# A change to a kernel

A Trainium2 kernel in raw Bass. Each change is traced through the code before it is run; then its result is given, and at the end why.

## The inputs

From the reference program:

~~~python
kernel_name = 'mk_flamingo_gated_d1_seqx_r2_28b499'
~~~

The reference program's inputs, by name, type and shape:

~~~text
x: float32 [8, 512, 512]
ctx_768: float32 [8, 77, 384]
mask_BxS2_bf1: bool [8, 77]
g_xattn: float32 [1]
g_ffn: float32 [1]
L0_xattn_g_norm: float32 [512]
L0_xattn_null_kv: float32 [2, 64]
L0_xattn_Wq: float32 [512, 1024]
L0_xattn_Wkv: float32 [384, 2048]
L0_xattn_Wout: float32 [1024, 512]
L0_xattn_g_out: float32 [512]
L0_ffn_W: float32 [8, 512, 512]
L0_ffn_b: float32 [8, 512]
L0_ffn_logits: float32 [8]
L0_ffn_u: float32 [8]
~~~

## The kernel

This version passes the check below. Parts that the changes do not touch are left out, as marked.

~~~python
from contextlib import ExitStack
import concourse.bass as bass
from concourse import mybir
F32 = mybir.dt.float32
F32R = mybir.dt.float32r
U32 = mybir.dt.uint32
U8 = mybir.dt.uint8
ALU = mybir.AluOpType
ACT = mybir.ActivationFunctionType
AX = mybir.AxisListType
P = 128
EPS = 1e-5
MASKED = 3.0e38
DH = 64
def flamingo_program(nc, x, ctx_t, mask, g_xattn, g_ffn, g_norm, null_kv, w_q, w_kv, w_out, g_out,
                     ffn_w, ffn_b, ffn_logits, ffn_u, out):
    B, N, D = x.shape
    C, BJ = ctx_t.shape
    J = BJ // B
    JN = J + 1
    INNER = w_q.shape[1]
    E = ffn_w.shape[0]
    TT = N // P
    DC = D // P
    CC = C // P
    NU = INNER // P
    HALF = NU // 2
    W2 = 2 * JN
    JH = BJ // 2
    VT = (BJ + P - 1) // P
# ... lines 31 to 34 left out
    def sb(name, shape, dt=F32):
        return stack.enter_context(nc.sbuf_tensor(name, shape, dt))
    def sem(name):
        return stack.enter_context(nc.semaphore(name))
    k_dram = nc.dram_tensor("k_dram", (2, INNER, BJ), F32, kind="Internal").ap()
    v_dram = nc.dram_tensor("v_dram", (BJ, INNER), F32, kind="Internal").ap()
    with stack:
        ps = stack.enter_context(nc.psum_tensor("ps", [P, 8, 512], F32))
        SCORE, WORK = 4, 5
        wq_hi = sb("wq_hi", [P, DC, INNER], F32R)
        wq_lo = sb("wq_lo", [P, DC, INNER], F32R)
        xt_hi = sb("xt_hi", [P, 2, DC, N], F32R)
        xt_lo = sb("xt_lo", [P, 2, DC, N], F32R)
        k_bd = sb("k_bd", [P, 2, NU, W2], F32R)
        v_sb = sb("v_sb", [JN, INNER])
        xin = sb("xin", [P, TT, D])
        stage = sb("stage", [P, 3, 1024])
# ... lines 52 to 60 left out
        route = sb("route", [1, 10, 8])
        route_i = sb("route_i", [1, 8], U32)
        x_stat = sb("x_stat", [P, TT, 6])
        x_mv = sb("x_mv", [P, TT, 2])
        x_var = sb("x_var", [P, TT])
        x_rstd = sb("x_rstd", [P, TT])
        y_stat = sb("y_stat", [P, TT, 6])
        y_mv = sb("y_mv", [P, TT, 2])
        y_var = sb("y_var", [P, TT])
        y_rstd = sb("y_rstd", [P, TT])
        z_stat = sb("z_stat", [P, TT, 6])
        z_mv = sb("z_mv", [P, TT, 2])
        z_var = sb("z_var", [P, TT])
        z_rstd = sb("z_rstd", [P, TT])
        z_nmr = sb("z_nmr", [P, TT])
        s_top = sb("s_top", [P, 2 * TT])
        s_sum = sb("s_sum", [P, 2 * TT])
        s_rcp = sb("s_rcp", [P, 2 * TT])
        early = ExitStack()
        with early:
            def esb(name, shape, dt=F32):
                return early.enter_context(nc.sbuf_tensor(name, shape, dt))
            wkv_hi = esb("wkv_hi", [P, 2, CC, INNER], F32R)
            wkv_lo = esb("wkv_lo", [P, 2, CC, INNER], F32R)
            ctx_in = esb("ctx_in", [P, CC, BJ])
            k_st = esb("k_st", [P, 3, 2, BJ], F32R)
            v_st = esb("v_st", [P, 2, INNER])
            ctx_hi = esb("ctx_hi", [P, CC, BJ], F32R)
            ctx_lo = esb("ctx_lo", [P, CC, BJ], F32R)
        wo_hi = sb("wo_hi", [P, NU, D], F32R)
        wo_lo = sb("wo_lo", [P, NU, D], F32R)
        wf_hi = sb("wf_hi", [P, DC, D], F32R)
        wf_lo = sb("wf_lo", [P, DC, D], F32R)
        q_hi = sb("q_hi", [P, N], F32R)
        q_lo = sb("q_lo", [P, N], F32R)
        prob = sb("prob", [P, 2, 2 * TT, JN])
        p_t = sb("p_t", [JN, 2, N])
        o_hi = sb("o_hi", [P, N], F32R)
        o_lo = sb("o_lo", [P, N], F32R)
        zn = sb("zn", [P, 2, D])
        row = sb("row", [P, TT, D])
        zt_hi = sb("zt_hi", [P, 2, DC, P], F32R)
        zt_lo = sb("zt_lo", [P, 2, DC, P], F32R)
        x_res = sb("x_res", [P, TT, D])
        mask_u8 = sb("mask_u8", [P, B * J], U8)
        s_ctx_in = [sem(f"s_ctx_in{c}") for c in range(CC)]
        s_gn_in = sem("s_gn_in")
        s_const_in = sem("s_const_in")
# ... lines 109 to 132 left out
        s_k_hi = sem("s_k_hi")
        s_k_lo = sem("s_k_lo")
        s_v_mm = sem("s_v_mm")
        s_v_act = sem("s_v_act")
        s_v_dve = sem("s_v_dve")
        s_kz = sem("s_kz")
        s_null_hi = sem("s_null_hi")
# ... lines 140 to 163 left out
        s_o_lo = sem("s_o_lo")
        s_xt_lo = sem("s_xt_lo")
        s_x_bn = sem("s_x_bn")
        s_x_mv = sem("s_x_mv")
# ... lines 168 to 174 left out
        s_z_mv = sem("s_z_mv")
        s_z_var = sem("s_z_var")
        s_z_nmr = sem("s_z_nmr")
        s_zt_lo = sem("s_zt_lo")
        s_res = sem("s_res")
        s_sub = sem("s_sub")
        s_prob = sem("s_prob")
        s_x_rstd = sem("s_x_rstd")
        s_xn = sem("s_xn")
        s_y_rstd = sem("s_y_rstd")
        s_z_rstd = sem("s_z_rstd")
        s_x1b = sem("s_x1b")
        chunks = [w_kv[c * P:(c + 1) * P, h * INNER:(h + 1) * INNER] for h in range(2) for c in range(CC)]
        chunks += [w_q[c * P:(c + 1) * P, :] for c in range(DC)]
        chunks += [w_out[2 * c * P:2 * (c + 1) * P, :].rearrange("(a p) d -> p a d", p=P) for c in range(NU // 2)]
        W_K, W_V, W_Q, W_O = 0, CC, 2 * CC, 2 * CC + DC
        W_F = W_O + NU // 2
        W_END = W_F + DC // 2
        def stage_of(n):
            s = stage[:, n % 3, :]
            return s if n < W_O else s.rearrange("p (a d) -> p a d", a=2)
        def parts_of(n):
            if n < W_Q:
                return wkv_hi[:, n // CC, n % CC, :], wkv_lo[:, n // CC, n % CC, :], None
            if n < W_O:
                c = n - W_Q
                return wq_hi[:, c, :], wq_lo[:, c, :], gn[:, c:c + 1]
            if n < W_F:
                c = 2 * (n - W_O)
                return wo_hi[:, c:c + 2, :], wo_lo[:, c:c + 2, :], None
            c = 2 * (n - W_F)
            return wf_hi[:, c:c + 2, :], wf_lo[:, c:c + 2, :], tanh_g[:, 1:2]
        EARLY_V = 2
        KEY_SPLITS = {7: CC + 2, 9: W_Q, 12: W_Q + 1}
        RING_SPLITS = {0: W_Q + 2, 3: W_Q + 3}
        def value_rows(n):
            return n // 2, min(P, BJ - n // 2 * P)
        def when(engine, semaphore, count):
            if not isinstance(count, int) or count > 0:
                engine.wait_ge(semaphore, count)
        def splits_in(b, u):
            if isinstance(b, int) and b == 0:
                return {1: [W_O], 3: [W_O + 1], 4: [W_O + 2], 5: [W_O + 3], 6: [W_F], 7: [W_F + 1]}.get(u, [])
            return []
        def run(engine, slot):
            for u in range(NU):
                slot(0, u)
            with engine.Fori(1, B - 1) as b:
                for u in range(NU):
                    slot(b, u)
            for u in range(NU):
                slot(B - 1, u)
            for u in range(3):
                slot(B, u)
        def has(b):
            if isinstance(b, int):
                return b < B, b + 1 < B, 0 < b < B
            return True, True, True
        def unit_back(b, u, lag):
            there = not isinstance(b, int) or 0 <= NU * b + u - lag < NU * B
            return there, (u - lag) % NU
        X_STATS_A, X_STATS_B = {0: [0], 1: [2]}, {0: [1], 1: [3]}
        X_NORM_A, X_NORM_B = {1: [0], 2: [2, 3]}, {1: [1]}
        X_TURN_5, X_TURN_7 = {1: [0], 3: [3]}, {1: [1], 2: [2]}
        ring = [("v", n) for n in range(4)] + [("x", 0), ("v", 4), ("x", 1), ("v", 5), ("x", 2), ("x", 3)]
        V_LATE = {0: (6, 7), 1: (8, 9)}
        assert 2 * VT == 10
        psum_scores = ps[:, SCORE, 0:2 * W2].rearrange("p (g j) -> p g j", j=JN)
        block = stack.enter_context(nc.Block())
        @block.sync
        def _(sp):
            def load_stage(n, src):
                if n >= 3:
                    sp.wait_ge(s_w_lo, n - 2)
                sp.dma_start(stage_of(n), src).then_inc(s_stage_in[n % 3], 16)
            def load_keys(b, h):
                for part in range(2):
                    for e in range(2):
                        src = k_dram[part, h * HALF * P:(h + 1) * HALF * P, bass.ds(b * J, J)]
                        src = src.rearrange("(u e d) j -> e d u j", u=HALF, e=2)[e]
                        dst = k_bd[DH * e:DH * (e + 1), part, h * HALF:(h + 1) * HALF, JN * e:JN * e + J]
                        sp.dma_start(dst.bitcast(F32), src).then_inc(s_k_in[h], 16)
            def load_values(b, h):
                cols = slice(h * HALF * P, (h + 1) * HALF * P)
                sp.dma_start(v_sb[0:J, cols], v_dram[bass.ds(b * J, J), cols]).then_inc(s_v_in[h], 16)
            def load_x(b, t):
                sp.dma_start(xin[:, t, :], x_tok[bass.ds(b * N + t * P, P), :]).then_inc(s_x_in[t], 16)
            for c in range(CC):
                sp.dma_start(ctx_in[:, c, :], ctx_t[c * P:(c + 1) * P, :]).then_inc(s_ctx_in[c], 16)
                load_stage(c, chunks[c])
            sp.dma_start(gn[:], g_norm).then_inc(s_gn_in, 16)
            for n in range(CC, W_Q):
                load_stage(n, chunks[n])
            for t in range(TT):
                load_x(0, t)
            for c in range(NU):
                sp.wait_ge(s_k_lo, 2 * (c + 1))
                for part in range(2):
                    sp.dma_start(k_dram[part, c * P:(c + 1) * P, :], k_st[:, c % 3, part, :].bitcast(F32))\
                        .then_inc(s_k_out[c % 3], 16)
                if c in (0, 1, 2, 5):
                    n = W_Q + min(c, 3)
                    load_stage(n, chunks[n])
            def store_values(m):
                rows = min(P, BJ - m * P)
                sp.wait_ge(s_v_act, m + 1)
                sp.wait_ge(s_v_dve, m + 1)
                sp.dma_start(v_dram[m * P:m * P + rows, :], v_st[0:rows, m % 2, :]).then_inc(s_v_out[m % 2], 16)
            store_values(0)
            store_values(1)
            sp.wait_ge(s_kz, 2)
            for i in range(3):
                sp.wait_ge(s_k_out[i], 32 * ((NU + 2 - i) // 3))
            load_keys(0, 0)
            sp.wait_ge(s_v_out[0], 16)
            for h in range(2):
                load_values(0, h)
            store_values(2)
            for t in range(TT):
                sp.wait_ge(s_xt_mm, t + 1)
                load_x(1, t)
            load_stage(W_O, chunks[W_O])
            load_keys(0, 1)
            store_values(3)
            load_stage(W_O + 1, chunks[W_O + 1])
            store_values(4)
            sp.wait_ge(s_expert, 1)
            expert = sp.value_load(route_i[0:1, 0:1], min_val=0, max_val=E - 1)
            sp.dma_start(bias[:], ffn_b[bass.ds(expert, 1), :].partition_broadcast(P)
                         .rearrange("p a d -> p (a d)")).then_inc(s_bias_in, 16)
            load_stage(W_O + 2, chunks[W_O + 2])
            load_stage(W_O + 3, chunks[W_O + 3])
            for c in range(DC // 2):
                src = ffn_w[bass.ds(expert, 1), 2 * c * P:2 * (c + 1) * P, :]
                load_stage(W_F + c, src.rearrange("a (c p) d -> p (a c) d", p=P))
            sp.wait_ge(s_v_out[0], 16 * ((VT + 1) // 2))
            sp.wait_ge(s_v_out[1], 16 * (VT // 2))
            def batch(b):
                cur, nxt, _ = has(b)
                prev = not (isinstance(b, int) and b == 0)
                if cur and prev:
                    when(sp, s_pv_mm, NU * b)
                    load_values(b, 1)
                if nxt:
# ... lines 319 to 342 left out
            batch(B - 1)
            batch(B)
            sp.wait_ge(s_out, 16 * TT * B)
        @block.tensor
        def _(pe):
            def three(out_ap, terms, first, last):
                mm = None
                for n, (a_hi, a_lo, b_hi, b_lo) in enumerate(terms):
                    pe.matmul(out_ap, a_hi, b_hi, start=(first and n == 0), stop=False)
                    pe.matmul(out_ap, a_lo, b_hi, start=False, stop=False)
                    mm = pe.matmul(out_ap, a_hi, b_lo, start=False, stop=(last and n == len(terms) - 1))
                return mm
            def turn_x(b, t, bank):
                pe.wait_ge(s_ident, 2)
                when(pe, s_xn, TT * b + t + 1)
                for c in range(DC):
                    mm = pe.transpose(ps[:, bank, c * P:(c + 1) * P], xin[:, t, c * P:(c + 1) * P], ident[:])
                mm.then_inc(s_xt_mm, 1)
            def keys(j, chunks_of_k):
                c, h = j // 2, j % 2
                cols, toks = slice(c * P, (c + 1) * P), slice(h * JH, (h + 1) * JH)
                return three(ps[:, (j + 2) % 8, 0:JH],
                             [(wkv_hi[:, 0, k, cols], wkv_lo[:, 0, k, cols], ctx_hi[:, k, toks], ctx_lo[:, k, toks])
                              for k in chunks_of_k], chunks_of_k[0] == 0, chunks_of_k[-1] == CC - 1)
            def values(n, bank):
                m, rows = value_rows(n)
                toks, cols = slice(m * P, m * P + rows), slice(n % 2 * 512, (n % 2 + 1) * 512)
                three(ps[0:rows, bank, :],
                      [(ctx_hi[:, k, toks], ctx_lo[:, k, toks], wkv_hi[:, 1, k, cols], wkv_lo[:, 1, k, cols])
                       for k in range(CC)], True, True).then_inc(s_v_mm, 1)
            for k in range(CC):
                pe.wait_ge(s_ctx_lo, k + 1)
                pe.wait_ge(s_w_lo, k + 1)
                for j in range(8):
                    mm = keys(j, [k])
                    if k == CC - 1:
                        mm.then_inc(s_k_mm, 1)
            for j in range(8, 2 * NU):
                pe.wait_ge(s_k_lo, j - 7)
                keys(j, list(range(CC))).then_inc(s_k_mm, 1)
            pe.wait_ge(s_w_lo, 2 * CC)
            for i, (kind, n) in enumerate(ring):
                if i < 8:
                    pe.wait_ge(s_k_lo, 9 + i)
                else:
                    before, n_before = ring[i - 8]
                    if before == "x":
                        pe.wait_ge(s_xt_lo, n_before + 1)
                    else:
                        pe.wait_ge((s_v_act, s_v_dve)[n_before % 2], n_before // 2 + 1)
                if kind == "x":
                    turn_x(0, n, (i + 2) % 8)
                    continue
                values(n, (i + 2) % 8)
            pe.wait_ge(s_v_act, 3)
            pe.wait_ge(s_v_dve, 3)
            pe.wait_ge(s_w_lo, W_O)
            def scores(b, u, half):
                for tt in range(2):
                    toks = slice((2 * half + tt) * P, (2 * half + tt + 1) * P)
                    mm = three(ps[:, SCORE, tt * W2:(tt + 1) * W2],
                               [(q_hi[:, toks], q_lo[:, toks], k_bd[:, 0, u, :], k_bd[:, 1, u, :])], True, True)
                mm.then_inc(s_s_mm, 1)
            def turn_z(b, t, bank):
                when(pe, s_zn, TT * (b - 1) + t + 1)
                for c in range(DC):
                    mm = pe.transpose(ps[:, bank, c * P:(c + 1) * P], zn[:, t % 2, c * P:(c + 1) * P], ident[:])
                mm.then_inc(s_zt_mm, 1)
            def feed_forward(b, t, bank):
                when(pe, s_zt_lo, TT * (b - 1) + t + 1)
                i = t % 2
                three(ps[:, bank, :], [(zt_hi[:, i, c, :], zt_lo[:, i, c, :], wf_hi[:, c, :], wf_lo[:, c, :])
                                       for c in range(DC)], True, True).then_inc(s_f_mm, 1)
            def slot(b, u):
                cur, nxt, prev = has(b)
                g = b * NU + u
                pv, vu = unit_back(b, u, 2)
                yv, yu = unit_back(b, u, 3)
                if cur:
                    if nxt and u in (2, 4):
                        when(pe, s_xt_lo, TT * (b + 1) + {2: 1, 4: 4}[u])
                    if prev and u in (6, 7):
                        when(pe, s_zt_lo, TT * (b - 1) + u - 4)
                    if u == 0:
                        when(pe, s_xt_lo, TT * (b + 1))
                    par = b % 2
                    cols = slice(u * P, (u + 1) * P)
                    three(ps[:, WORK, :], [(wq_hi[:, c, cols], wq_lo[:, c, cols], xt_hi[:, par, c, :], xt_lo[:, par, c, :])
                                           for c in range(DC)], True, True).then_inc(s_q_mm, 1)
                late = V_LATE.get(u, ()) if isinstance(b, int) and b == 0 else ()
                if late:
                    values(late[0], late[0] - 6)
                if pv:
                    when(pe, s_masked, 2 * g if cur else 2 * NU * B)
                    if not cur:
                        when(pe, s_o_lo, g - 2)
                    when(pe, s_prob, g - 1)
                    for e in range(2):
                        for t in range(TT):
                            mm = pe.transpose(ps[0:JN, WORK + 1 + e, t * P:(t + 1) * P],
                                              prob[:, u % 2, 2 * t + e, :], ident[:])
                        mm.then_inc(s_pt_mm, 1)
                if yv:
                    when(pe, s_o_lo, g - 2)
                    if yu % 2 == 0 and not (isinstance(b, int) and b > 1):
                        pe.wait_ge(s_w_lo, W_O + yu // 2 + 1)
                    for t in range(TT):
                        if yu == 0 and not (isinstance(b, int) and b == 0):
                            when(pe, s_y, TT * (b - 1) + t + 1)
                        toks = slice(t * P, (t + 1) * P)
                        three(ps[:, t, :], [(o_hi[:, toks], o_lo[:, toks], wo_hi[:, yu, :], wo_lo[:, yu, :])],
                              yu == 0, yu == NU - 1).then_inc(s_y_mm, 1)
                if cur:
                    if u % HALF == 0:
                        when(pe, s_k_in[u // HALF], 64 * (b + 1))
                        if isinstance(b, int) and b == 0:
                            pe.wait_ge(s_null, 1)
                    if u < 2 and not pv:
                        when(pe, s_masked, 2 * g)
                    when(pe, s_q_lo, g + 1)
                    for t in X_TURN_5.get(u, []) if nxt else []:
                        turn_x(b + 1, t, WORK)
                    if prev and u >= 5:
                        turn_z(b, u - 4, WORK)
                    scores(b, u, 0)
                if pv:
                    when(pe, s_pt, 2 * (g - 1))
                    if vu % HALF == 0:
                        vb = b if u >= 2 else b - 1
                        when(pe, s_v_in[vu // HALF], 16 * (vb + 1))
                        if isinstance(b, int) and b == 0:
                            pe.wait_ge(s_null_v, 16)
                    for e in range(2):
                        cols = slice(vu * P + e * DH, vu * P + (e + 1) * DH)
                        mm = pe.matmul(ps[DH * e:DH * (e + 1), WORK + 1, :], v_sb[:, cols], p_t[:, e, :],
                                       start=True, stop=True)
                    mm.then_inc(s_pv_mm, 1)
                if late:
                    values(late[1], late[1] - 6)
                for t in X_TURN_7.get(u, []) if nxt else []:
                    turn_x(b + 1, t, WORK + 2)
                if prev and u == 4:
                    turn_z(b, 0, WORK + 2)
                if prev and u >= 5:
                    if u == 5 and not (isinstance(b, int) and b > 1):
                        pe.wait_ge(s_w_lo, W_END)
                    feed_forward(b, u - 5, WORK + 2)
                    if u == 7:
                        when(pe, s_o_lo, g - 1)
                        feed_forward(b, 3, WORK + 1)
                if cur:
                    when(pe, s_masked, 2 * g + 1)
                    scores(b, u, 1)
            run(pe, slot)
            turn_z(B, 0, SCORE)
            for t in range(TT):
                if 0 < t < TT - 1:
                    turn_z(B, t + 1, SCORE + t + 1)
                pe.wait_ge(s_y, TT * (B - 1) + t + 1)
                feed_forward(B, t, t)
                if t == 0:
                    turn_z(B, 1, SCORE + 1)
        @block.scalar
        def _(act):
            def split_hi(n):
                hi, _, factor = parts_of(n)
                act.wait_ge(s_stage_in[n % 3], 16 * (n // 3 + 1))
                if n == W_Q:
                    act.wait_ge(s_gn_in, 16)
                if factor is None:
                    act.activation(hi, stage_of(n), ACT.Copy).then_inc(s_w_hi, 1)
                else:
                    act.activation(hi, stage_of(n), ACT.Copy, scale=factor).then_inc(s_w_hi, 1)
            def x_hi(b, t, bank):
                when(act, s_xt_mm, TT * b + t + 1)
                act.activation(xt_hi[:, b % 2, :, t * P:(t + 1) * P],
                               ps[:, bank, :].rearrange("p (c n) -> p c n", c=DC), ACT.Copy).then_inc(s_xt_hi, 1)
            act.dma_start(route[:, 0, :], ffn_logits.rearrange("(a e) -> a e", a=1)).then_inc(s_route_in, 16)
            act.dma_start(route[:, 1, :], ffn_u.rearrange("(a e) -> a e", a=1)).then_inc(s_route_in, 16)
            for c in range(CC):
                act.wait_ge(s_ctx_in[c], 16)
                act.activation(ctx_hi[:, c, :], ctx_in[:, c, :], ACT.Copy).then_inc(s_ctx_hi, 1)
                split_hi(c)
            def values_left(n, bank):
                m, rows = value_rows(n)
                if m >= 2:
                    act.wait_ge(s_v_out[m % 2], 16 * (m // 2))
                act.wait_ge(s_v_mm, n + 1)
                act.activation(v_st[0:rows, m % 2, 0:512], ps[0:rows, bank, :], ACT.Copy).then_inc(s_v_act, 1)
            act.wait_ge(s_route_in, 32)
            act.activation(route[:, 2, :], route[:, 1, :], ACT.Ln).then_inc(s_ra, 1)
# ... lines 534 to 541 left out
            act.activation(tanh_g[:], gates[:], ACT.Tanh).then_inc(s_tanh, 1)
            for n in range(CC, CC + EARLY_V):
                split_hi(n)
            for j in range(2 * NU):
# ... lines 546 to 549 left out
                act.activation(k_st[:, c % 3, 0, h * JH:(h + 1) * JH], ps[:, (j + 2) % 8, 0:JH], ACT.Copy,
                               scale=DH ** -0.5).then_inc(s_k_hi, 1)
                if j in KEY_SPLITS:
                    split_hi(KEY_SPLITS[j])
            for i, (kind, n) in enumerate(ring):
                if kind == "x":
                    x_hi(0, n, (i + 2) % 8)
                elif n % 2 == 0:
                    values_left(n, (i + 2) % 8)
                if i in RING_SPLITS:
                    split_hi(RING_SPLITS[i])
            act.wait_ge(s_kz, 2)
            act.wait_ge(s_null_in, 32)
# ... lines 563 to 566 left out
            def y_out(b, t):
                when(act, s_y_mm, TT * (b * NU - 1) + t + 1)
                act.activation(row[:, t, :], ps[:, t, :], ACT.Copy).then_inc(s_y, 1)
            def norm_z(b, t):
                when(act, s_z_nmr, TT * (b - 1) + t + 1)
                act.activation(zn[:, t % 2, :], row[:, t, :], ACT.Identity, bias=z_nmr[:, t:t + 1],
                               scale=z_rstd[:, t:t + 1]).then_inc(s_zn, 1)
            def z_hi(b, t, bank):
                when(act, s_zt_mm, TT * (b - 1) + t + 1)
                if t >= 2:
                    when(act, s_f_mm, TT * (b - 1) + t - 1)
                act.activation(zt_hi[:, t % 2, :, :], ps[:, bank, :].rearrange("p (c n) -> p c n", c=DC),
                               ACT.Copy).then_inc(s_zt_hi, 1)
            def slot(b, u):
                cur, nxt, prev = has(b)
                g = b * NU + u
                sv, _ = unit_back(b, u, 1)
                pv, _ = unit_back(b, u, 2)
                if prev and u >= 5:
                    norm_z(b, u - 4)
                if cur:
                    when(act, s_s_mm, 2 * g)
                    when(act, s_q_mm, g + 1)
                    act.activation(q_hi[:], ps[:, WORK, :], ACT.Copy).then_inc(s_q_hi, 1)
                if sv:
                    when(act, s_sub, g)
                    i = (u - 1) % 2
                    act.activation(prob[:, i, :, :], prob[:, i, :, :], ACT.Exp).then_inc(s_exp, 1)
                if isinstance(b, int) and b == 0 and u in V_LATE:
                    values_left(V_LATE[u][0], V_LATE[u][0] - 6)
                if pv:
                    when(act, s_pv_mm, g - 2)
                    for e in range(2):
                        when(act, s_pt_mm, 2 * (g - 2) + e + 1)
                        act.activation(p_t[:, e, :], ps[0:JN, WORK + 1 + e, :], ACT.Copy).then_inc(s_pt, 1)
                if prev and u == 4:
                    norm_z(b, 0)
                if prev and u == 2:
                    when(act, s_res_in, 16 * b)
                    for t in range(3):
                        y_out(b, t)
                for t in X_TURN_5.get(u, []) if nxt else []:
                    x_hi(b + 1, t, WORK)
                if prev and u >= 5:
                    z_hi(b, u - 4, WORK)
                if pv:
                    when(act, s_y_mm, TT * (g - 2))
                    when(act, s_pv_mm, g - 1)
                    act.activation(o_hi[:], ps[:, WORK + 1, :], ACT.Copy).then_inc(s_o_hi, 1)
                for t in X_TURN_7.get(u, []) if nxt else []:
                    x_hi(b + 1, t, WORK + 2)
                if prev and u == 4:
                    z_hi(b, 0, WORK + 2)
                if prev and u == 2:
                    y_out(b, 3)
                for n in splits_in(b, u):
                    if n == W_O:
                        act.wait_ge(s_v_mm, 2 * VT)
                    split_hi(n)
            run(act, slot)
            when(act, s_res_in, 16 * B)
            for t in range(TT):
                y_out(B, t)
            for t in range(TT):
                norm_z(B, t)
                z_hi(B, t, SCORE + t)
        @block.vector
        def _(dve):
            def split_lo(n):
                hi, lo, factor = parts_of(n)
                dve.wait_ge(s_w_hi, n + 1)
                if factor is None:
                    dve.tensor_tensor(lo, stage_of(n), hi.bitcast(F32), ALU.subtract).then_inc(s_w_lo, 1)
                else:
                    dve.scalar_tensor_tensor(out=lo, in0=stage_of(n), scalar=factor, in1=hi.bitcast(F32),
                                             op0=ALU.mult, op1=ALU.subtract).then_inc(s_w_lo, 1)
            def after(semaphore, count):
                if not isinstance(count, int):
                    count = dve.snap(dve.to_reg(count))
                    dve.wait_ge(s_ctx_lo, 1)
                dve.wait_ge(semaphore, count)
            def x_stats(b, t):
                dve.wait_ge(s_x_in[t], 16 * (b + 1))
                dve.bn_stats(x_stat[:, t, :], xin[:, t, :]).then_inc(s_x_bn, 1)
                after(s_x_bn, TT * b + t + 1)
                dve.bn_aggr(x_mv[:, t, :], x_stat[:, t, :]).then_inc(s_x_mv, 1)
                dve.wait_ge(s_x_mv, TT * b + t + 1)
                dve.tensor_scalar(x_var[:, t:t + 1], x_mv[:, t, 1:2], 1.0 + EPS, EPS * EPS,
                                  ALU.mult, ALU.add).then_inc(s_x_var, 1)
            def x_norm(b, t):
                when(dve, s_x_rstd, TT * b + t + 1)
                dve.tensor_scalar(xin[:, t, :], xin[:, t, :], x_mv[:, t, 0:1], x_rstd[:, t:t + 1],
                                  ALU.subtract, ALU.mult).then_inc(s_xn, 1)
            def x_lo(b, t, bank):
                when(dve, s_xt_hi, TT * b + t + 1)
                cols = slice(t * P, (t + 1) * P)
                dve.tensor_tensor(xt_lo[:, b % 2, :, cols], ps[:, bank, :].rearrange("p (c n) -> p c n", c=DC),
                                  xt_hi[:, b % 2, :, cols].bitcast(F32), ALU.subtract).then_inc(s_xt_lo, 1)
            def values_right(n, bank):
                m, rows = value_rows(n)
                if m >= 2:
                    dve.wait_ge(s_v_out[m % 2], 16 * (m // 2))
                dve.wait_ge(s_v_mm, n + 1)
                dve.tensor_copy(v_st[0:rows, m % 2, 512:1024], ps[0:rows, bank, :]).then_inc(s_v_dve, 1)
            dve.memset(k_bd[:, 0].bitcast(F32), 0.0).then_inc(s_kz, 1)
            dve.memset(k_bd[:, 1].bitcast(F32), 0.0).then_inc(s_kz, 1)
            for c in range(CC):
                dve.wait_ge(s_ctx_hi, c + 1)
                dve.tensor_tensor(ctx_lo[:, c, :], ctx_in[:, c, :], ctx_hi[:, c, :].bitcast(F32),
                                  ALU.subtract).then_inc(s_ctx_lo, 1)
                split_lo(c)
                if c == CC - 1:
                    dve.wait_ge(s_route_in, 32)
                    dve.tensor_reduce(route[:, 8, 0:1], route[:, 0, :], AX.X, ALU.max, negate=True).then_inc(s_rd, 1)
# ... lines 681 to 683 left out
            dve.tensor_scalar(route[:, 5, :], route[:, 0, :], route[:, 8, 0:1], route[:, 9, 1:2],
                              ALU.add, ALU.subtract).then_inc(s_rd, 1)
            dve.wait_ge(s_mask_in, 16)
            dve.tensor_scalar(mask_bias[:, :, 0:J], mask_u8[:].rearrange("p (b j) -> p b j", b=B), 1.0, MASKED,
                              ALU.subtract, ALU.mult).then_inc(s_mask, 1)
            dve.wait_ge(s_rd, 3)
            dve.tensor_tensor(route[:, 6, :], route[:, 5, :], route[:, 3, :], ALU.subtract).then_inc(s_rd, 1)
            dve.wait_ge(s_rd, 4)
            dve.max(route[:, 7, :], route[:, 6, :]).then_inc(s_rd, 1)
            dve.wait_ge(s_rd, 5)
            dve.max_index(route_i[:], route[:, 7, :], route[:, 6, :]).then_inc(s_expert, 1)
            for n in range(CC, CC + EARLY_V):
                split_lo(n)
            for j in range(2 * NU):
                c, h = j // 2, j % 2
                dve.wait_ge(s_k_hi, j + 1)
                toks = slice(h * JH, (h + 1) * JH)
                dve.scalar_tensor_tensor(out=k_st[:, c % 3, 1, toks], in0=ps[:, (j + 2) % 8, 0:JH], scalar=DH ** -0.5,
                                         in1=k_st[:, c % 3, 0, toks].bitcast(F32), op0=ALU.mult,
                                         op1=ALU.subtract).then_inc(s_k_lo, 1)
                if j in KEY_SPLITS:
                    split_lo(KEY_SPLITS[j])
                if j in (8, 10, 12, 14):
                    x_stats(0, j // 2 - 4)
                if j in (10, 12, 14):
                    x_norm(0, j // 2 - 5)
            for i, (kind, n) in enumerate(ring):
                if i == 0:
                    x_norm(0, TT - 1)
                if kind == "x":
                    x_lo(0, n, (i + 2) % 8)
                elif n % 2 == 1:
                    values_right(n, (i + 2) % 8)
                if i in RING_SPLITS:
                    split_lo(RING_SPLITS[i])
            dve.wait_ge(s_null_hi, 2)
            for e in range(2):
                rows = slice(DH * e, DH * (e + 1))
                nl = dve.scalar_tensor_tensor(out=k_bd[rows, 1, :, JN * e + J], in0=null_k[rows, 0:1].to_broadcast([DH, NU]),
                                              scalar=DH ** -0.5, in1=k_bd[rows, 0, :, JN * e + J].bitcast(F32),
                                              op0=ALU.mult, op1=ALU.subtract)
            nl.then_inc(s_null, 1)
            dve.wait_ge(s_gout_in, 16)
            dve.wait_ge(s_tanh, 1)
            dve.tensor_scalar(gout[:], gout[:], tanh_g[:, 0:1], None, ALU.mult)
            def y_stats(b, tiles):
                for t in tiles:
                    when(dve, s_y, TT * (b - 1) + t + 1)
                    dve.bn_stats(y_stat[:, t, :], row[:, t, :]).then_inc(s_y_bn, 1)
            def y_moments(b, tiles):
                after(s_y_bn, TT * (b - 1) + tiles[-1] + 1)
                for t in tiles:
                    dve.bn_aggr(y_mv[:, t, :], y_stat[:, t, :]).then_inc(s_y_mv, 1)
                dve.wait_ge(s_y_mv, TT * (b - 1) + tiles[-1] + 1)
                span = slice(tiles[0], tiles[-1] + 1)
                dve.tensor_scalar(y_var[:, span], y_mv[:, span, 1], EPS, None, ALU.add).then_inc(s_y_var, 1)
            def y_gain(b, t):
                dve.scalar_tensor_tensor(out=row[:, t, :], in0=row[:, t, :], scalar=y_mv[:, t, 0:1], in1=gout[:],
                                         op0=ALU.subtract, op1=ALU.mult).then_inc(s_yg, 1)
            def x1(b, t, powers):
                when(dve, s_y_rstd, powers)
                dve.wait_ge(s_yg, TT * (b - 1) + t + 1)
                dve.scalar_tensor_tensor(out=row[:, t, :], in0=row[:, t, :], scalar=y_rstd[:, t:t + 1],
                                         in1=x_res[:, t, :], op0=ALU.mult, op1=ALU.add).then_inc(s_x1, 1)
            def x1_stats(b, t):
                dve.wait_ge(s_x1, TT * (b - 1) + t + 1)
                dve.bn_stats(z_stat[:, t, :], row[:, t, :]).then_inc(s_z_bn, 1)
                after(s_z_bn, TT * (b - 1) + t + 1)
                dve.bn_aggr(z_mv[:, t, :], z_stat[:, t, :]).then_inc(s_z_mv, 1)
                dve.wait_ge(s_z_mv, TT * (b - 1) + t + 1)
                dve.tensor_scalar(z_var[:, t:t + 1], z_mv[:, t, 1:2], EPS, None, ALU.add).then_inc(s_z_var, 1)
            def z_shift(b, t):
                when(dve, s_z_rstd, TT * (b - 1) + t + 1)
                dve.scalar_tensor_tensor(out=z_nmr[:, t:t + 1], in0=z_mv[:, t, 0:1], scalar=-1.0,
                                         in1=z_rstd[:, t:t + 1], op0=ALU.mult, op1=ALU.mult).then_inc(s_z_nmr, 1)
            def z_lo(b, t, bank):
                when(dve, s_zt_hi, TT * (b - 1) + t + 1)
                dve.tensor_tensor(zt_lo[:, t % 2, :, :], ps[:, bank, :].rearrange("p (c n) -> p c n", c=DC),
                                  zt_hi[:, t % 2, :, :].bitcast(F32), ALU.subtract).then_inc(s_zt_lo, 1)
            def result(b, t, bank):
                when(dve, s_x1b, TT * (b - 1) + t + 1)
                when(dve, s_f_mm, TT * (b - 1) + t + 1)
                dve.tensor_tensor(row[:, t, :], ps[:, bank, :], row[:, t, :], ALU.add).then_inc(s_res, 1)
            def unmask(b, u, half):
                when(dve, s_s_mm, 2 * (b * NU + u) + half + 1)
                dve.tensor_tensor(prob[:, u % 2, 4 * half:4 * half + 4, :], psum_scores,
                                  mask_bias[:, bass.ds(b, 1), :].to_broadcast([P, 4, JN]),
                                  ALU.add).then_inc(s_masked, 1)
            def slot(b, u):
# ... lines 773 to 784 left out
                if prev and u in (4, 5, 6):
                    y_gain(b, u - 3)
                    x1(b, u - 3, b)
                for t in X_NORM_A.get(u, []) if nxt else []:
                    x_norm(b + 1, t)
                for t in X_STATS_A.get(u, []) if nxt and not first else []:
                    x_stats(b + 1, t)
                if cur:
                    when(dve, s_q_hi, g + 1)
# ... lines 794 to 799 left out
                    when(dve, s_prob, g - 1)
                    dve.reciprocal(s_rcp[:], s_sum[:]).then_inc(s_rcp_ok, 1)
                if prev and u == 4:
                    z_shift(b, 0)
                if prev and u in (4, 5, 6):
                    x1_stats(b, u - 3)
                if prev and u == 3:
                    y_gain(b, 0)
                    x1(b, 0, b)
                for t in (X_STATS_A.get(u, []) if first else []) + X_STATS_B.get(u, []) if nxt else []:
                    x_stats(b + 1, t)
                for t in X_NORM_B.get(u, []) if nxt else []:
                    x_norm(b + 1, t)
                if isinstance(b, int) and b == 0 and u == 5:
                    dve.wait_ge(s_bias_in, 16)
                    dve.tensor_scalar(bias[:], bias[:], tanh_g[:, 1:2], None, ALU.mult).then_inc(s_bias, 1)
                if cur:
                    if u == 0 and isinstance(b, int) and b == 0:
                        dve.wait_ge(s_mask, 1)
                    when(dve, s_pt_mm, 2 * (g - 1))
                    unmask(b, u, 0)
                if isinstance(b, int) and b == 0 and u in V_LATE:
                    values_right(V_LATE[u][1], V_LATE[u][1] - 6)
                for t in X_TURN_5.get(u, []) if nxt else []:
                    x_lo(b + 1, t, WORK)
                if prev and u >= 5:
                    z_lo(b, u - 4, WORK)
                if prev and u == 2:
                    y_stats(b, [0, 1])
                if pv:
                    when(dve, s_o_hi, g - 1)
                    dve.tensor_tensor(o_lo[:], ps[:, WORK + 1, :], o_hi[:].bitcast(F32), ALU.subtract)\
                        .then_inc(s_o_lo, 1)
                for t in X_TURN_7.get(u, []) if nxt else []:
                    x_lo(b + 1, t, WORK + 2)
                if prev and u == 4:
                    z_lo(b, 0, WORK + 2)
                if prev and u >= 5:
                    result(b, u - 5, WORK + 2)
                if prev and u == 7:
                    result(b, 3, WORK + 1)
                if cur:
                    unmask(b, u, 1)
                    when(dve, s_masked, 2 * g + 2)
                    dve.tensor_reduce(s_top[:], prob[:, u % 2, :, :], AX.X, ALU.max).then_inc(s_top_ok, 1)
# ... lines 845 to 847 left out
            def lag(t):
                y_stats(B, [t])
                y_moments(B, [t])
# ... lines 851 to 871 left out
        def _(pool):
            def spread(ap):
                return ap.rearrange("p (g o) -> p g o", o=1).to_broadcast([P, 2 * TT, JN])
            def x_power(b, t):
                when(pool, s_x_var, TT * b + t + 1)
                pool.tensor_tensor(x_rstd[:, t:t + 1], x_var[:, t:t + 1], half_neg[:, 0:1], ALU.pow)\
                    .then_inc(s_x_rstd, 1)
            def z_power(b, t):
                when(pool, s_z_var, TT * (b - 1) + t + 1)
                pool.tensor_tensor(z_rstd[:, t:t + 1], z_var[:, t:t + 1], half_neg[:, 0:1], ALU.pow)\
                    .then_inc(s_z_rstd, 1)
            def add_bias(b, t):
                when(pool, s_zn, TT * (b - 1) + t + 1)
                pool.tensor_tensor(row[:, t, :], row[:, t, :], bias[:], ALU.add).then_inc(s_x1b, 1)
# ... lines 886 to 890 left out
            pool.dma_start(v_sb[J:JN, :].rearrange("a (h d) -> a h d", d=DH),
                          null_kv[1:2, :].rearrange("a (h d) -> a h d", h=1).to_broadcast([1, INNER // DH, DH]))\
                .then_inc(s_null_v, 16)
            pool.dma_start(mask_u8[:], mask.rearrange("b j -> (b j)").partition_broadcast(P)).then_inc(s_mask_in, 16)
# ... lines 895 to 902 left out
            def slot(b, u):
# ... lines 904 to 916 left out
                if sv:
                    when(pool, s_rcp_ok, g)
                    pool.tensor_tensor(prob[:, i, :, :], prob[:, i, :, :], spread(s_rcp[:]), ALU.mult)\
                        .then_inc(s_prob, 1)
                for t in {0: [0, 1], 1: [2, 3]}.get(u, []) if nxt else []:
                    x_power(b + 1, t)
                if prev and u >= 4:
# ... lines 924 to 929 left out
            def y_power(t):
                pool.wait_ge(s_y_var, B + t)
                pool.tensor_tensor(y_rstd[:, t:t + 1], y_var[:, t:t + 1], half_neg[:, 0:1], ALU.pow)\
                    .then_inc(s_y_rstd, 1)
# ... lines 934 to 942 left out
_INS = ["x", "ctx_768", "mask_BxS2_bf1", "g_xattn", "g_ffn", "L0_xattn_g_norm", "L0_xattn_null_kv", "L0_xattn_Wq",
        "L0_xattn_Wkv", "L0_xattn_Wout", "L0_xattn_g_out", "L0_ffn_W", "L0_ffn_b", "L0_ffn_logits", "L0_ffn_u"]
def kernel(**inputs):
# ... lines 946 to 951 left out
    for name in _INS:
# ... lines 953 to 961 left out
        args.append(nc.dram_tensor(f"in_{name}", a.shape, mb.dt.from_np(a.dtype), kind="ExternalInput").ap())
    shape = inputs["x"].shape
    args.append(nc.dram_tensor("out_0", shape, mb.dt.float32, kind="ExternalOutput").ap())
    flamingo_program(nc, *args)
    r = run_bass_kernel_spmd(nc, [arrays], core_ids=[0])
    return r.results[0]["out_0"]
~~~

## The check

Each version is built for the chip and then run in the instruction-level simulator with its race detector on. The run must end, and the outputs must be finite and agree with the reference within bounds. A version can fail by a data race, a semaphore race, a deadlock, NaN or inf, wrong values, a read of memory that it has not written, or a refusal by the build. The simulator fills memory that was never written with NaN and refuses most reads of bytes that still belong to an earlier tile.

## Change 1, to the kernel above

~~~diff
--- before.py
+++ after.py
@@ -80,8 +80,10 @@
         with early:
             def esb(name, shape, dt=F32):
                 return early.enter_context(nc.sbuf_tensor(name, shape, dt))
-            wkv_hi = esb("wkv_hi", [P, 2, CC, INNER], F32R)
-            wkv_lo = esb("wkv_lo", [P, 2, CC, INNER], F32R)
+            wk_hi = esb("wk_hi", [P, CC, INNER], F32R)
+            wk_lo = esb("wk_lo", [P, CC, INNER], F32R)
+            wv_hi = esb("wv_hi", [P, CC, INNER], F32R)
+            wv_lo = esb("wv_lo", [P, CC, INNER], F32R)
             ctx_in = esb("ctx_in", [P, CC, BJ])
             k_st = esb("k_st", [P, 3, 2, BJ], F32R)
             v_st = esb("v_st", [P, 2, INNER])
@@ -194,8 +196,10 @@
             s = stage[:, n % 3, :]
             return s if n < W_O else s.rearrange("p (a d) -> p a d", a=2)
         def parts_of(n):
+            if n < W_V:
+                return wk_hi[:, n, :], wk_lo[:, n, :], None
             if n < W_Q:
-                return wkv_hi[:, n // CC, n % CC, :], wkv_lo[:, n // CC, n % CC, :], None
+                return wv_hi[:, n - W_V, :], wv_lo[:, n - W_V, :], None
             if n < W_O:
                 c = n - W_Q
                 return wq_hi[:, c, :], wq_lo[:, c, :], gn[:, c:c + 1]
@@ -206,7 +210,7 @@
             return wf_hi[:, c:c + 2, :], wf_lo[:, c:c + 2, :], tanh_g[:, 1:2]
         EARLY_V = 2
         KEY_SPLITS = {7: CC + 2, 9: W_Q, 12: W_Q + 1}
-        RING_SPLITS = {0: W_Q + 2, 3: W_Q + 3}
+        RING_SPLITS = {0: W_Q + 2, 2: W_Q + 3}
         def value_rows(n):
             return n // 2, min(P, BJ - n // 2 * P)
         def when(engine, semaphore, count):
@@ -214,7 +218,7 @@
                 engine.wait_ge(semaphore, count)
         def splits_in(b, u):
             if isinstance(b, int) and b == 0:
-                return {1: [W_O], 3: [W_O + 1], 4: [W_O + 2], 5: [W_O + 3], 6: [W_F], 7: [W_F + 1]}.get(u, [])
+                return {1: [W_O], 2: [W_O + 1], 4: [W_O + 2], 5: [W_O + 3], 6: [W_F], 7: [W_F + 1]}.get(u, [])
             return []
         def run(engine, slot):
             for u in range(NU):
@@ -236,8 +240,8 @@
         X_STATS_A, X_STATS_B = {0: [0], 1: [2]}, {0: [1], 1: [3]}
         X_NORM_A, X_NORM_B = {1: [0], 2: [2, 3]}, {1: [1]}
         X_TURN_5, X_TURN_7 = {1: [0], 3: [3]}, {1: [1], 2: [2]}
-        ring = [("v", n) for n in range(4)] + [("x", 0), ("v", 4), ("x", 1), ("v", 5), ("x", 2), ("x", 3)]
-        V_LATE = {0: (6, 7), 1: (8, 9)}
+        ring = [("v", n) for n in range(4)] + [("x", t) for t in range(TT)]
+        V_LATE = {0: (4, 5), 1: (6, 7), 2: (8, 9)}
         assert 2 * VT == 10
         psum_scores = ps[:, SCORE, 0:2 * W2].rearrange("p (g j) -> p g j", j=JN)
         block = stack.enter_context(nc.Block())
@@ -362,13 +366,13 @@
                 c, h = j // 2, j % 2
                 cols, toks = slice(c * P, (c + 1) * P), slice(h * JH, (h + 1) * JH)
                 return three(ps[:, (j + 2) % 8, 0:JH],
-                             [(wkv_hi[:, 0, k, cols], wkv_lo[:, 0, k, cols], ctx_hi[:, k, toks], ctx_lo[:, k, toks])
+                             [(wk_hi[:, k, cols], wk_lo[:, k, cols], ctx_hi[:, k, toks], ctx_lo[:, k, toks])
                               for k in chunks_of_k], chunks_of_k[0] == 0, chunks_of_k[-1] == CC - 1)
             def values(n, bank):
                 m, rows = value_rows(n)
                 toks, cols = slice(m * P, m * P + rows), slice(n % 2 * 512, (n % 2 + 1) * 512)
                 three(ps[0:rows, bank, :],
-                      [(ctx_hi[:, k, toks], ctx_lo[:, k, toks], wkv_hi[:, 1, k, cols], wkv_lo[:, 1, k, cols])
+                      [(ctx_hi[:, k, toks], ctx_lo[:, k, toks], wv_hi[:, k, cols], wv_lo[:, k, cols])
                        for k in range(CC)], True, True).then_inc(s_v_mm, 1)
             for k in range(CC):
                 pe.wait_ge(s_ctx_lo, k + 1)
@@ -382,20 +386,13 @@
                 keys(j, list(range(CC))).then_inc(s_k_mm, 1)
             pe.wait_ge(s_w_lo, 2 * CC)
             for i, (kind, n) in enumerate(ring):
-                if i < 8:
-                    pe.wait_ge(s_k_lo, 9 + i)
-                else:
-                    before, n_before = ring[i - 8]
-                    if before == "x":
-                        pe.wait_ge(s_xt_lo, n_before + 1)
-                    else:
-                        pe.wait_ge((s_v_act, s_v_dve)[n_before % 2], n_before // 2 + 1)
+                pe.wait_ge(s_k_lo, 9 + i)
                 if kind == "x":
                     turn_x(0, n, (i + 2) % 8)
                     continue
                 values(n, (i + 2) % 8)
-            pe.wait_ge(s_v_act, 3)
-            pe.wait_ge(s_v_dve, 3)
+            pe.wait_ge(s_v_act, 2)
+            pe.wait_ge(s_v_dve, 2)
             pe.wait_ge(s_w_lo, W_O)
             def scores(b, u, half):
                 for tt in range(2):
@@ -431,7 +428,10 @@
                                            for c in range(DC)], True, True).then_inc(s_q_mm, 1)
                 late = V_LATE.get(u, ()) if isinstance(b, int) and b == 0 else ()
                 if late:
-                    values(late[0], late[0] - 6)
+                    if u == 2:
+                        pe.wait_ge(s_v_act, 3)
+                        pe.wait_ge(s_v_dve, 3)
+                    values(late[0], (late[0] - 4) % 4)
                 if pv:
                     when(pe, s_masked, 2 * g if cur else 2 * NU * B)
                     if not cur:
@@ -478,7 +478,7 @@
                                        start=True, stop=True)
                     mm.then_inc(s_pv_mm, 1)
                 if late:
-                    values(late[1], late[1] - 6)
+                    values(late[1], (late[1] - 4) % 4)
                 for t in X_TURN_7.get(u, []) if nxt else []:
                     turn_x(b + 1, t, WORK + 2)
                 if prev and u == 4:
@@ -593,7 +593,7 @@
                     i = (u - 1) % 2
                     act.activation(prob[:, i, :, :], prob[:, i, :, :], ACT.Exp).then_inc(s_exp, 1)
                 if isinstance(b, int) and b == 0 and u in V_LATE:
-                    values_left(V_LATE[u][0], V_LATE[u][0] - 6)
+                    values_left(V_LATE[u][0], (V_LATE[u][0] - 4) % 4)
                 if pv:
                     when(act, s_pv_mm, g - 2)
                     for e in range(2):
@@ -620,7 +620,7 @@
                 if prev and u == 2:
                     y_out(b, 3)
                 for n in splits_in(b, u):
-                    if n == W_O:
+                    if n == W_O + 2:
                         act.wait_ge(s_v_mm, 2 * VT)
                     split_hi(n)
             run(act, slot)
@@ -819,7 +819,7 @@
                     when(dve, s_pt_mm, 2 * (g - 1))
                     unmask(b, u, 0)
                 if isinstance(b, int) and b == 0 and u in V_LATE:
-                    values_right(V_LATE[u][1], V_LATE[u][1] - 6)
+                    values_right(V_LATE[u][1], (V_LATE[u][1] - 4) % 4)
                 for t in X_TURN_5.get(u, []) if nxt else []:
                     x_lo(b + 1, t, WORK)
                 if prev and u >= 5:
~~~

### Trace

1. The hunks in order.
 - Allocation: `wkv_hi`/`wkv_lo` become `wk_hi`, `wk_lo`, `wv_hi`, `wv_lo`, each `[P, CC, INNER]`.
 - `parts_of`: chunks below `W_V` go to wk, chunks below `W_Q` go to wv.
 - `RING_SPLITS`: chunk `W_Q + 3` moves from ring position 3 to position 2.
 - `splits_in`: `W_O + 1` moves from u=3 to u=2.
 - `ring`: four values, then four x turns. `V_LATE` is now {0: (4,5), 1: (6,7), 2: (8,9)}.
 - `keys`/`values`: operand renames.
 - PE ring: the branch for positions 8 and up is gone; the waits after the ring on `s_v_act`/`s_v_dve` drop from 3 to 2.
 - PE slot: waits for 3 at u==2; late banks become `(n - 4) % 4`, for both late matmul groups.
 - ACT and DVE late evacuations: the same bank formula.
 - ACT: the `s_v_mm` wait moves from chunk `W_O` to `W_O + 2`.
 - The sync block is not touched.

2. Sizes. The split order must be contiguous: CC, CC+1, CC+2, then `9: W_Q` with `W_Q = 2 * CC`, so CC=3 and W_Q=6. The q chunks 6 to 9 give DC=4, D=512, W_O=10, W_F=14. `range(8, 2 * NU)` with `s_k_lo` reaching 16 and the u==7 slots give NU=8, INNER=1024, and TT=4. VT=5 gives ten value groups.

3. Does the new layout let a late weight overwrite a live value weight? Each early weight tensor is 3*1024*4 = 12 KiB: wk_hi 0-12, wk_lo 12-24, wv_hi 24-36, wv_lo 36-48, relative to the start of the early region, if the freed space is reused from its start. wo_hi takes 0-16, wo_lo 16-32, wf_hi 32-40, wf_lo 40-48. Chunk 10 writes 0-4 and 16-20; chunk 11 writes 4-8 and 20-24, all over wk. Chunk 12 writes 8-12 and 24-28, the latter over wv_hi, and `if n == W_O + 2: act.wait_ge(s_v_mm, 2 * VT)` precedes it. Its lo part waits for `s_w_hi`, so it follows too. wk was last read by the key matmuls, whose `s_k_mm` completions precede `s_k_lo` 16. The total is unchanged at 48 KiB. Under that placement the overlay holds.

4. Who writes the new names? `parts_of(0..2)` gives wk, and `parts_of(3..5)` gives wv with index n-3. PE waits for `s_w_lo` k+1 before keys and 2*CC = 6 before values. Both closed.

5. Ring banks. Position i uses bank (i+2)%8: v0..v3 in 2,3,4,5 and x0..x3 in 6,7,0,1. Eight positions use eight banks once, each behind `pe.wait_ge(s_k_lo, 9 + i)`, last 16. The removed branch guarded only positions 8 and 9, which no longer exist. After the ring, counts of 2 cover v0..v3; value counts are per parity, so v2 is `s_v_act` 2 and v3 is `s_v_dve` 2. SCORE (4) and WORK (5) are free.

6. Late banks. v4, v5 go to 0 and 1, last used by x2 and x3; `when(pe, s_xt_lo, TT * (b + 1))` = 4 at u=0 precedes them. v6, v7 go to 2 and 3, covered by the counts of 2. v8, v9 return to 0 and 1 behind counts of 3, which are v4 and v5 evacuated. At u=3 the y matmuls start in banks 0 to 3 behind `s_o_lo` >= 1, which DVE posts in slot 2 after `values_right(9, 1)`, itself after waiting on s_v_mm 10; that o_lo also waits on an o_hi that ACT issues after `values_left(8, 0)`. The bank order closes.

7. Split moves. Chunk 9 is loaded at c==5 in the SP key loop, before any value store, behind `s_w_lo` >= 7. Moving it to ring position 2 on both engines keeps the same order and closes.

8. The producers of values 4 and 5 have moved, so every consumer of the third count matters. The unchanged sync stream runs: `store_values(0)`, `store_values(1)`, `load_keys(0, 0)`, `load_values(0, h)`, `store_values(2)`, then `for t in range(TT): sp.wait_ge(s_xt_mm, t + 1); load_x(1, t)`. `store_values(2)` does `sp.wait_ge(s_v_act, 3)` and `sp.wait_ge(s_v_dve, 3)`. Where does DVE post its third? In the ring it evacuates odd n only: 1 and 3, so `s_v_dve` is 2 when the ring ends. The third is `values_right(5, 1)`, in `slot(0, 0)`.

9. What stands before that call in DVE's slot(0, 0)? The printed lines include `for t in (X_STATS_A.get(u, []) if first else []) + X_STATS_B.get(u, []) if nxt else []: x_stats(b + 1, t)`. With b=0, `has(0)` gives nxt true because batch 1 exists, and `X_STATS_B[0]` is [1]. So `x_stats(1, 1)` is issued whatever `first` is, and begins with `dve.wait_ge(s_x_in[t], 16 * (b + 1))`, here `s_x_in[1]` >= 32. Only afterwards come `unmask(b, u, 0)` and `values_right(V_LATE[u][1], ...)`.

10. Can another DMA raise `s_x_in[1]` to 32? `load_x(0, 1)` gives 16. The second 16 comes from `load_x(1, 1)`, behind `store_values(2)` on SP. The loads inside `batch` are partly left out, but `batch` is called later still in the same SP stream. The ACT stream prints no x load, and the pool's x-related work shown is arithmetic; `load_x` is local to the sync block.

11. The cycle: DVE waits for `s_x_in[1]` >= 32, stuck at 16. SP waits for `s_v_dve` >= 3, stuck at 2. Each engine executes its own stream in order, with its own program counter, so neither can pass its wait. Before the change, v5 was ring position 7 and DVE posted the third count before slot(0, 0); that ordering went with the ring hunk.

12. Remaining places, briefly. `values_left(4)` needs `s_v_out[0]` >= 16, given by `store_values(0)`. Chunk 11 at u=2 needs SP past `store_values(3)`, whose v6 and v7 are in slot 1; that order would hold, but SP never gets there.

13. Weighing. Overlay, banks and renames raise no race on the printed lines. The SP/DVE cycle does not depend on timing and is met in the first unit of the first batch, before any output. The forecast is that this version stops in a deadlock.

Verdict before the run: it deadlocks (chance of passing: 3 in 100).

### Result

The version deadlocked.

~~~text
DeadlockException: Deadlock detected!
simulate(): machine quiescent with 58 timeline(s) still parked — deadlock:
  core 0 I-120: parked on SemWait { wait: SyncWait { sync_type: semaphore, id: 143, ant_name: Some("s_v_dve"), wait_mode: sem_ge_imm, wait_value: Some(3), wait_reg: None }, receive_overhead_ns: 0 }
  core 0 I-2499: parked on SemWait { wait: SyncWait { sync_type: semaphore, id: 150, ant_name: Some("s_s_mm"), wait_mode: sem_ge_imm, wait_value: Some(2), wait_reg: None }, receive_overhead_ns: 4 }
  core 0 I-3207: parked on SemWait { wait: SyncWait { sync_type: semaphore, id: 109, ant_name: Some("s_x_in0"), wait_mode: sem_ge_imm, wait_value: Some(32), wait_reg: None }, receive_overhead_ns: 7 }
  core 0 I-4143: parked on SemWait { wait: SyncWait { sync_type: semaphore, id: 174, ant_name: Some("s_x_var"), wait_mode: sem_ge_imm, wait_value: Some(5), wait_reg: None }, receive_overhead_ns: 35 }
[cut]
~~~

## Trying a fix

Step 11 found the cycle: `s_v_dve` at 3 is SP in `store_values(2)`. The message's `s_x_in0` at 32 is `x_stats(1, 0)`, one call before step 9's. `s_s_mm` 2 (ACT) and `s_x_var` 5 (pool) follow; the rest is cut. The batch 1 x loads must precede that store.

~~~diff
--- before.py
+++ after.py
@@ -294,8 +294,8 @@
             for h in range(2):
                 load_values(0, h)
-            store_values(2)
             for t in range(TT):
                 sp.wait_ge(s_xt_mm, t + 1)
                 load_x(1, t)
+            store_values(2)
             load_stage(W_O, chunks[W_O])
             load_keys(0, 1)
~~~

The x loads need only `s_xt_mm` 1 to 4, all posted in the ring, so DVE reaches `values_right(5, 1)` and the store follows. Chunk `W_O` is needed at the end of slot 1; chunk `W_O + 1`, behind `store_values(3)`, at the end of slot 2; values 8 and 9 need only `store_values(2)`. Counts and space stay unchanged. Left-out lines and the unproved overlay placement remain the risk. Chance of passing: 88 in 100.

The patched version passed the check.

The pass confirms that the swap breaks the cycle; the patched version was not run on a chip. The patch cures the fault and keeps the whole change: `store_values(2)` merely follows waits that the ring already meets. The forecast's "values 8 and 9 need only `store_values(2)`" is too narrow: their evacuations also wait for `s_v_mm` 9 and 10. Calling `values_right(5, 1)` before `x_stats(1, 0)` would likely serve too, left-out lines permitting.

## Why change 1 failed

Each engine runs its own stream in order, so a wait holds back everything queued behind it, including a DMA that the awaited engine needs first. The rule comes from the separate instruction streams and semaphores. The original kernel had the same sync order, but DVE evacuated group 5 in the ring, before `slot(0, 0)`.

The waits are the program's own. The Trainium skill's page on debugging hangs lists unsatisfiable semaphore waits as a cause, so a chip would hang too (not run).

The trace in hindsight. The deciding work is steps 8 to 10, which hold: the third `s_v_dve` count sits in `slot(0, 0)`, behind an `x_stats` wait that only a later `load_x(1, t)` can meet.

Step 11 is false in detail: "DVE waits for `s_x_in[1]` >= 32, stuck at 16". DVE stops one call earlier, on `s_x_in0`; the cycle is the same. The definition of `first` is left out, and step 9 avoided depending on it.

The failing run left untested the overlay argument of step 3 and the part of step 6 on values 6 to 9; it had already passed `values_left(4, 0)`, since ACT stands at `s_s_mm` 2 in slot 1. The patched version ran through those places and passed, which agrees with both, though the placement assumed in step 3 is still not shown.

To carry over. When a producer is moved later, as values 4 and 5 were here, find every wait on its count in the other engines' streams and check whether anything queued behind that wait is needed before the producer's new place.
